# A change to a kernel

A Trainium2 kernel in raw Bass. Each change is traced through the code before it is run; then its result is given, and at the end why.

## The inputs

The reference program's inputs, by name, type and shape:

~~~text
x: float32 [4, 512, 128]
ctx_1024: float32 [4, 77, 128]
L0_ffn_gate_w: float32 [128, 8]
L0_ffn_bias: float32 [8]
L0_ffn_up_w: float32 [8, 128, 512]
L0_ffn_up_b: float32 [8, 512]
L0_ffn_down_w: float32 [8, 512, 128]
L0_ffn_down_b: float32 [8, 128]
L0_ffn_sw_up: float32 [128, 512]
L0_ffn_sb_up: float32 [512]
L0_ffn_sw_down: float32 [512, 128]
L0_ffn_sb_down: float32 [128]
~~~

## The kernel

This version passes the check below. Parts that the changes do not touch are left out, as marked.

~~~python
from contextlib import ExitStack
import concourse.bass as bass
from concourse import mybir
F32 = mybir.dt.float32
F16 = mybir.dt.float16
BF16 = mybir.dt.bfloat16
U32 = mybir.dt.uint32
ALU = mybir.AluOpType
ACT = mybir.ActivationFunctionType
AX_X = mybir.AxisListType.X
P = 128
B, S, H = 4, 512, 128
SMALL = 77
TILES = B * S // P
TPB = S // P
BLOCKS = 16
W = S // BLOCKS
STEPS = SMALL + BLOCKS - 1
LANES = B * BLOCKS
DIST_BOUNDS = 0, 4, 16, 40, STEPS
PAIRS = 2 * (W + 1)
SHIP_BOUNDS = 0, 40, 62, 86, STEPS
PER = 3
QS = -(-(SMALL + 1) // PER)
ABOVE = PER * QS - SMALL
GROUP = 32
READ_BOUNDS = 0, *((s - BLOCKS + ABOVE + 1) // PER for s in SHIP_BOUNDS[2:-1]), QS
LOW = 4 * S
LAG = 14
TERMS = 3
PAD = BLOCKS - 1
PITCH = B * S
DRAM_ROWS = SMALL + 2 * PAD + (B - 1) * BLOCKS
CHOICE_PITCH = 2 * PITCH
D_PIECES = 11
BIG = 1e30
EPS = 1e-5
E, TOP = 8, 2
I = 4 * H
NCH = I // P
SLOTS = 2
Y_SLOTS = 4
HALVES = 2
ET = 2 * P
PARTS = ET // P
TILES_EACH = B * S // ET
CAPACITY = B * S + ET
PAD_ROW = E * CAPACITY
POOL_PATH = B - 1
ROW_HOMES = 10
ROUTED = (0, TPB), (TPB, TILES)
EXPERT_TILES = (TOP * B * S + E * (ET - 1)) // ET
EARLY_BATCHES = B - 1
FULL_FIRST = -(-(TOP * EARLY_BATCHES * S - E * (ET - 1)) // ET)
WSCALE = 256.0
OUT_SCALE = 0.1
def build(nc, x, ctx_in, gate_w, gate_b, up_w, up_b, down_w, down_b, sw_up, sb_up, sw_down, sb_down, out):
    with ExitStack() as stack:
        def sb(name, shape, dt=F32):
            return stack.enter_context(nc.sbuf_tensor(name, shape, dt))
        def sem(name):
            return stack.enter_context(nc.semaphore(name))
        banks = [stack.enter_context(nc.psum_tensor(f"bank{i}", [P, 512], F32)) for i in range(8)]
        arena_a = sb("arena_a", [P, STEPS * (W + 1)])
        arena_b = sb("arena_b", [P, max((STEPS + 1) * (W + 1), (B - 1) * NCH * S // 2)])
        arena_c = sb("arena_c", [P, STEPS * (W + 1)])
        arena_d = sb("arena_d", [P, STEPS * PAIRS])
# ... lines 68 to 72 left out
        arena_g = sb("arena_g", [P, (STEPS + 1) * PAIRS])
# ... lines 74 to 109 left out
        def piece(n):
            return arena_d[:, n * I:(n + 1) * I] if n < D_PIECES else arena_g[:, (n - D_PIECES) * I:(n - D_PIECES + 1) * I]
        exits = arena_b[:, 0:PER * S].bitcast(F16).rearrange("p (k s) -> p k s", k=PER)
        def halves(arena, first, n=1):
            return arena[:, first * S // 2:(first + n) * S // 2].bitcast(F16)
        targets = [halves(arena_b, 2 * PER + k) for k in range(PER)]
# ... lines 116 to 130 left out
        up_hi = sb("up_hi", [P, (E + 1) * I], F16)
        up_lo = sb("up_lo", [P, (E + 1) * I], F16)
        down_hi = sb("down_hi", [P, (E + 1) * I], F16)
        down_lo = sb("down_lo", [P, (E + 1) * I], F16)
# ... lines 135 to 140 left out
        tile_bias = sb("tile_bias", [P, EXPERT_TILES, NCH])
# ... lines 142 to 180 left out
        tile_column = sb("tile_column", [EXPERT_TILES, 1], U32)
# ... lines 182 to 188 left out
        at_turn = arena_c[:, TILES * (H + 2):TILES * (H + 2) + EXPERT_TILES * TILES_EACH]
        def within(arena, start, shape, dt=F32):
            n = 1
            for m in shape:
                n *= m
            n = n // 2 if dt == F16 else n
            view = arena[:, start:start + n]
            view = view.bitcast(F16) if dt == F16 else view
            names = " ".join("abc"[:len(shape)])
            sizes = dict(zip("abc", shape))
            return view.rearrange(f"p ({names}) -> p {names}", **sizes), start + n
        x_flat = x_sb[:].rearrange("p n d -> p (n d)")
        result, at = within(x_flat, 0, (B, TPB, H))
        hid, at = within(arena_f, 0, (SLOTS, HALVES, I * PARTS // HALVES))
        hid_hi, at = within(arena_d, TILES * H, (SLOTS, HALVES, I * PARTS // HALVES), F16)
        shared_hi = [within(arena_b, b * NCH * S // 2, (NCH, S), F16)[0] for b in range(B - 1)]
        shared_hi.append(within(arena_f, STEPS * PAIRS - NCH * S // 2, (NCH, S), F16)[0])
        y_row, at = within(arena_d, at, (Y_SLOTS, PARTS, H))
        S_LAST = at
        xT, at = within(arena_a, TILES * P, (SLOTS, HALVES * ET), F16)
        x_row, at = within(arena_f, B * S, (ROW_HOMES, PARTS * (H + 2)))
        x_row = x_row.rearrange("p k (n d) -> p k n d", n=PARTS)
        hid_lo, at = within(arena_g, 0, (SLOTS, HALVES, I * PARTS // HALVES), F16)
        shared_g, at = within(arena_g, at, (2, S))
        shared_lo = []
        for b in range(B - 1):
            half, at = within(arena_g, at, (NCH, S), F16)
            shared_lo.append(half)
        shared_lo.append(within(arena_d, S_LAST, (NCH, S), F16)[0])
        row_and_place2, at = within(arena_c, 0, (TILES, H + 2))
        weight = row_and_place[:, :, H + 1], row_and_place2[:, :, H + 1]
        peak = sb("peak", [P, B, TPB])
        peak_eps = sb("peak_eps", [P, B, TPB])
        inv_peak = sb("inv_peak", [P, B, TPB])
        dist_dram = nc.dram_tensor("dist_dram", (DRAM_ROWS, PITCH), F32, kind="Internal")
        choice_dram = nc.dram_tensor("choice_dram", (DRAM_ROWS, CHOICE_PITCH), F16, kind="Internal")
        sorted_dram = nc.dram_tensor("sorted_dram", (PAD_ROW + ET, H + 2), F32, kind="Internal")
        expert_dram = nc.dram_tensor("expert_dram", (TOP * B * S, H), F32, kind="Internal")
# ... lines 227 to 324 left out
        xT_by_dve = sem("xT_by_dve")
        xT_by_act = sem("xT_by_act")
        up_done = sem("up_done")
        gelu_done = sem("gelu_done")
        hid_hi_ready = sem("hid_hi_ready")
        hid_ready = sem("hid_ready")
        y_done = sem("y_done")
        y_row_ready = sem("y_row_ready")
# ... lines 333 to 349 left out
        UP_BANK = 0
        XT_BANKS = 4, 7
        S_DOWN_BANKS = 2, 3
        S_UP_BANKS = 0, 1, 6, 7
        GATES_BANK = 4
        RANK_BANKS = 4, 5
        Y_BANKS = 5, 6
        SPLIT_BANKS = 5, 6
        WALK_BANK = 4
        WARM = 18
        SPARE_BANK = 4
        TERM_BANKS = 7, 4
        BOUNDS_BANK = 7
        def batch_tiles(b):
            return slice(b * TPB, (b + 1) * TPB)
        def by_batch(v):
            return v.rearrange("p (b n) -> p b n", n=TPB)
        def group_list(g):
            return list(range(g * TPB, (g + 1) * TPB))
        def skewed(dram, s0, s1):
            return bass.AP(tensor=dram, offset=(PAD + s0 - (BLOCKS - 1)) * PITCH + B * S - W,
                           ap=[[PITCH - W, LANES], [PITCH, s1 - s0], [1, W]])
        def matrix_rows(dram, r0, r1, b0=0, b1=B, c0=0, c1=S):
            return bass.AP(tensor=dram, offset=(PAD + r0 + BLOCKS * b0) * PITCH + (B - 1 - b0) * S + c0,
                           ap=[[PITCH, r1 - r0], [BLOCKS * PITCH - S, b1 - b0], [1, c1 - c0]])
        def tiles_of_yT(v, g):
            return v.rearrange("p (t c) -> p t c", c=P)[:, batch_tiles(g), :]
        def skewed_choice(s0, s1):
            return bass.AP(tensor=choice_dram, offset=(PAD + s0 - (BLOCKS - 1)) * CHOICE_PITCH + CHOICE_PITCH - 2 * W,
                           ap=[[CHOICE_PITCH - 2 * W, LANES], [CHOICE_PITCH, s1 - s0], [1, 2 * W]])
        def choice_rows(b, q0, q1):
            return bass.AP(tensor=choice_dram,
                           offset=(PAD + PER * q0 - ABOVE + BLOCKS * b) * CHOICE_PITCH + (B - 1 - b) * 2 * S,
                           ap=[[PER * CHOICE_PITCH, q1 - q0], [CHOICE_PITCH, PER], [1, 2 * S]])
        above_first = bass.AP(tensor=choice_dram, offset=(PAD - ABOVE) * CHOICE_PITCH + (B - 1) * 2 * S,
                              ap=[[BLOCKS * CHOICE_PITCH - 2 * S, B], [CHOICE_PITCH, ABOVE], [1, 2 * S]])
        def read_rows(engine, k, batches):
            q0, q1 = READ_BOUNDS[k - 1], READ_BOUNDS[k]
            for b in batches:
                engine.dma_start(row_plane[b * GROUP + q0:b * GROUP + q1, :].rearrange("q (t c) -> q t c", t=PER),
                                 choice_rows(b, q0, q1)).then_inc(rows_in, 16)
        def read_results(engine, k):
            for b in range(B):
                first = k * B * S + b * S
                engine.dma_start(by_token[k][:, b * S:(b + 1) * S].rearrange("p (n d) -> p n d", d=H),
                                 expert_dram.ap()[first:first + S, :].rearrange("(p n) d -> p n d", n=TPB)
                                 ).then_inc(by_token_in[b], 16)
        def cast_by_dve(n):
            return 3 <= n < (B - 1) * NCH and n % 3 == 0
        def casts_by_act(n):
            return sum(not cast_by_dve(k) for k in range(n + 1))
        def summed(n):
            return banks[n // TPB][:, n % TPB * H:(n % TPB + 1) * H]
# ... lines 403 to 450 left out
            def ship(k):
                s0, s1 = SHIP_BOUNDS[k], SHIP_BOUNDS[k + 1]
                sp.wait_ge(compared, s1)
                sp.dma_start(skewed_choice(s0, s1), choice[:, s0:s1].rearrange("l s a w -> l s (a w)")
                             ).then_inc(choice_out[k], 16)
# ... lines 456 to 465 left out
            def load(j, k):
                first = sp.value_load(tile_row[j:j + 1, 0:1], min_val=0, max_val=PAD_ROW)
                sp.dma_start(x_row[:, k], sorted_dram.ap()[bass.ds(first, ET), :].rearrange("(p n) d -> p n d", n=PARTS)
                             ).then_inc(x_row_in[k], 16)
            def pad(first):
                rows = sorted_dram.ap()[first, :].rearrange("(p n) d -> p n d", n=PARTS)
                sp.dma_start(rows, padding[:]).then_inc(pads_out, 16)
# ... lines 473 to 504 left out
        def _(pool):
# ... lines 506 to 580 left out
            def meet(q, column):
                group = slice(GROUP, 2 * GROUP)
                return pool.tensor_copy(met_at[group, q, :].unsqueeze(2), exits[group, :, column])
# ... lines 584 to 600 left out
            def scatter(k, t0, t1, done):
                for t in range(t0, t1):
                    if k and t % TPB == 0:
                        pool.wait_ge(second_in[t // TPB], 16)
                    elif t >= TPB and t % PARTS == 0:
                        pool.wait_ge(row_lo_by_pool, (t - TPB) // PARTS + 2)
                    src = row_and_place2 if k else row_and_place
                    pool.indirect_dma_start(
                        out=sorted_dram.ap(), in_=src[:, t, :], in_offset=None,
                        out_offset=bass.IndirectOffsetOnAxis(ap=slot[:, k, t:t + 1], axis=0)
                    ).then_inc(done, 16)
            def low_rows(t0):
                t = slice(t0, t0 + PARTS)
                pool.wait_ge(row_hi_ready, t0 // TPB + 1)
                pool.tensor_tensor(row_lo[:, t], y2[:, t, :], row_hi[:, t], ALU.subtract).then_inc(row_lo_by_pool, 1)
            pool.wait_ge(slots_ready, 1)
            scatter(0, 0, TPB, early_scattered)
# ... lines 618 to 635 left out
            for j in range(EXPERT_TILES):
                pool.wait_ge(y_row_ready, j + 1)
                for n in range(PARTS):
                    place_of = x_row[:, j % ROW_HOMES, n, H:H + 1].bitcast(U32)
# ... lines 640 to 645 left out
        def _(act):
# ... lines 647 to 654 left out
            for b in range(B + 1):
                if b < B:
                    t = batch_tiles(b)
                    act.wait_ge(var_ready, b + 1)
                    act.activation(sd[:, t], mv[:, t, 1], ACT.Sqrt, bias=eps[:]).then_inc(sd_ready, 1)
                if b:
                    act.wait_ge(yT_in_psum, b)
                    act.activation(yT[:, b - 1, :], banks[b - 1][:], ACT.Copy).then_inc(yT_ready, 1)
                    act.activation(ysqT[:, b - 1, :], banks[b - 1][:], ACT.Square).then_inc(yT_ready, 1)
            for b in range(B):
# ... lines 665 to 667 left out
            act.mul(shared_b[:], shared_b[:], WSCALE)
            act.mul(gate_ld[:], gate_ld[:], WSCALE).then_inc(scaled_ready, 1)
            act.wait_ge(biasT_in_psum, 1)
            act.activation(up_bias[:].rearrange("p e c -> p (e c)"), banks[0][:, 0:(E + 1) * NCH], ACT.Copy
                           ).then_inc(up_bias_ready, 1)
            act.wait_ge(scaled_ready, 1)
            act.activation(gate_hi[:], gate_ld[:], ACT.Copy).then_inc(small_hi, 1)
            for n in range(2 * (E + 1) + 1):
                if n < 2 * (E + 1):
# ... lines 677 to 680 left out
                if n:
                    lo = up_lo if n % 2 == 1 else down_lo
                    act.wait_ge(rest_in_psum, n)
                    act.activation(lo[:, (n - 1) // 2 * I:((n - 1) // 2 + 1) * I], banks[SPLIT_BANKS[(n - 1) % 2]][:],
                                   ACT.Copy).then_inc(halves_lo, 1)
            act.activation(minus_small[:], minus_one[0:SMALL, 0:SMALL], ACT.Copy)
            act.activation(ctx_terms[:, 0], ctx_sb[:], ACT.Copy).then_inc(terms_ready, 1)
            for k in range(1, TERMS):
                act.wait_ge(term_in_psum, k)
                act.activation(ctx_terms[:, k].rearrange("p b d -> p (b d)"), banks[TERM_BANKS[k - 1]][0:SMALL, :], ACT.Copy
                               ).then_inc(terms_ready, 1)
            for k in (2, 3):
                act.wait_ge(choice_out[k], 16)
                read_rows(act, k, range(B // 2, B))
            def keep(to, row, a, scale, done):
                act.activation(to.rearrange("p (k c) -> p k c", c=W), row_choice[:, row, :, a, :], ACT.Copy, scale=scale
                               ).then_inc(done, 1)
            act.wait_ge(rows_in, 16 * B * (len(READ_BOUNDS) - 1))
            keep(stays[0], 0, 0, 1.0, stays_ready)
            for row in range(1, PER):
                keep(lowered[row], row, 1, -LOW / 2, lowered_ready)
                keep(stays[row], row, 0, 1.0, stays_ready)
            def meet(q, column):
                group = slice(0, GROUP)
                return act.activation(met_at[group, q, :].unsqueeze(2), exits[group, :, column], ACT.Copy)
            act.wait_ge(whole_exits_ready, 1)
            walk(act, 0, meet).then_inc(walked_by_act, 1)
            def keep_sum(b):
                act.activation(x2[:, batch_tiles(b), :], banks[b][:].rearrange("p (n d) -> p n d", d=H), ACT.Copy
                               ).then_inc(x2_ready, 1)
            def deviation(g):
                t = batch_tiles(g)
                act.wait_ge(var2_ready, g + 1)
                act.activation(sd[:, t], mv[:, t, 1], ACT.Sqrt, bias=eps[:]).then_inc(sd2_ready, 1)
            def normalise(g):
                act.wait_ge(shift_ready, g + 1)
                for t in group_list(g):
                    act.activation(y2[:, t, :], summed(t), ACT.Identity, bias=shift[:, t:t + 1],
                                   scale=rstd[:, t:t + 1]).then_inc(y2_ready, 1)
            def turned_high(g):
                act.wait_ge(y2T_in_psum, g + 1)
                act.activation(tiles_of_yT(yT_hi, g), banks[4 + g][:].rearrange("p (b t) -> p b t", t=P),
                               ACT.Copy).then_inc(y2T_hi_ready, 1)
            def high_rows(g):
                act.wait_ge(y2_ready, TPB * (g + 1))
                act.activation(row_hi[:, batch_tiles(g)], y2[:, batch_tiles(g), :], ACT.Copy).then_inc(row_hi_ready, 1)
            def squash(i):
                t = slice(*ROUTED[i])
                act.wait_ge(logits_ready, i + 1)
                act.activation(score[:, t], logits[:, t], ACT.Sigmoid).then_inc(score_ready, 1)
# ... lines 731 to 750 left out
            def shared():
                def keep_down(b):
                    act.wait_ge(s_down_done, b + 1)
                    act.activation(accT[:, b * S:(b + 1) * S], banks[S_DOWN_BANKS[b % 2]][:], ACT.Identity,
                                   bias=shared_b[:]).then_inc(accT_ready, 1)
                for n in range(B * NCH):
                    act.wait_ge(s_up_done, n + 1)
                    b, c = n // NCH, n % NCH
                    if n >= 2:
                        act.wait_ge(s_hid_ready, n - 1)
                    act.activation(shared_g[:, n % 2, :], banks[S_UP_BANKS[n % len(S_UP_BANKS)]][:], ACT.Gelu,
                                   bias=up_bias[:, E, n % NCH:n % NCH + 1], scale=1.0 / WSCALE).then_inc(s_gelu_done, 1)
                    if not cast_by_dve(n):
                        act.wait_ge(s_gelu_done, n + 1)
                        act.activation(shared_hi[b][:, c, :], shared_g[:, n % 2, :], ACT.Copy).then_inc(s_hi_ready, 1)
                    if n == NCH - 1:
                        act.wait_ge(gatesT_in_psum, 1)
                        act.activation(gatesT[:], banks[GATES_BANK][:, 0:TILES * E], ACT.Copy).then_inc(gatesT_ready, 1)
                    if n % NCH == NCH - 1 and n >= 3 * NCH - 1:
                        keep_down(n // NCH - 2)
                for b in range(B - 2, B):
                    keep_down(b)
            def keep_turned(j, k):
                act.wait_ge(xT_in_psum, j + 1)
                act.activation(xT[:, k, :], banks[XT_BANKS[k]][:], ACT.Copy).then_inc(xT_by_act, 1)
            def gelu(j, k):
                for m in range(HALVES):
                    act.wait_ge(up_done, j * HALVES + (m + 1))
                    for q in range(NCH // HALVES):
                        cols = slice(q * ET, (q + 1) * ET)
                        bias = tile_bias[:, j:j + 1, m * (NCH // HALVES) + q]
                        last = act.activation(hid[:, k, m, cols], banks[UP_BANK + HALVES * k + m][:, cols], ACT.Gelu,
                                              bias=bias, scale=1.0 / WSCALE)
                    last.then_inc(gelu_done, 1)
            def y_copy(j):
                act.wait_ge(y_done, j + 1)
                if j >= Y_SLOTS:
                    act.wait_ge(y_row_out[j % Y_SLOTS], j // Y_SLOTS * (16 * PARTS))
                for n in range(PARTS):
                    last = act.activation(y_row[:, j % Y_SLOTS, n], banks[Y_BANKS[j % SLOTS]][:, n * H:(n + 1) * H],
                                          ACT.Copy, scale=x_row[:, j % ROW_HOMES, n, H + 1:H + 2])
                last.then_inc(y_row_ready, 1)
            shared()
            keep_turned(1, 1)
            act.wait_ge(tile_bias_ready, NCH)
            for j in range(EXPERT_TILES + SLOTS):
                if j >= SLOTS:
                    y_copy(j - SLOTS)
                if j < EXPERT_TILES:
                    gelu(j, j % SLOTS)
                if j + SLOTS < EXPERT_TILES and j % 2:
                    keep_turned(j + SLOTS, j % SLOTS)
            for k in range(Y_SLOTS):
                act.wait_ge(y_row_out[k], 16 * PARTS * len(range(k, EXPERT_TILES, Y_SLOTS)))
            read_results(act, 1)
            for b in range(B - 1):
                act.wait_ge(tail, 2 * b + 2)
                for n in range(TPB):
                    last = act.activation(result[:, b, n, :], summed(b * TPB + n), ACT.Copy, scale=inv_peak[:, b, n:n + 1])
                last.then_inc(scaled_by_act, 1)
        @block.tensor
        def _(pe):
            pe.wait_ge(const_ready, 1)
            pe.wait_ge(ctx_ld, 16)
            for b in range(B):
                mm = pe.transpose(banks[7][:, b * SMALL:(b + 1) * SMALL], ctx_sb[:, b, :], ident[0:SMALL, 0:SMALL])
            mm.then_inc(ctxT_in_psum, 1)
            for b in range(B + 1):
                if b < B:
                    for n in range(TPB):
                        pe.wait_ge(y_ready, b * TPB + n + 1)
                        mm = pe.transpose(banks[b][:, n * P:(n + 1) * P], y[:, b * TPB + n, :], ident[:])
                    mm.then_inc(yT_in_psum, 1)
                if b:
                    if b == 1:
# ... lines 826 to 846 left out
            for k in range(1, TERMS):
                o = banks[TERM_BANKS[k - 1]][0:SMALL, :]
                pe.matmul(o, ident[0:SMALL, 0:SMALL], ctx_sb[:].rearrange("p b d -> p (b d)"), start=True, stop=False)
                for n in range(k):
                    pe.wait_ge(terms_ready, n + 1)
                    mm = pe.matmul(o, minus_small[:], ctx_terms[:, n].rearrange("p b d -> p (b d)"), start=False,
                                   stop=n == k - 1)
                mm.then_inc(term_in_psum, 1)
            pe.wait_ge(up_bias_ready, 1)
            for b in range(B):
                pe.matmul(banks[b][:], ident[:], x_sb[:, batch_tiles(b), :].rearrange("p n d -> p (n d)"),
                          start=True, stop=False)
            def meet(q, column):
                return pe.matmul(banks[WALK_BANK][:, q * PER:(q + 1) * PER], minus_one[:], exits[:, :, column],
                                 start=True, stop=True)
# ... lines 862 to 866 left out
            for end in range(2):
                o = banks[BOUNDS_BANK][0:SMALL, end * B:(end + 1) * B]
                for k in range(PER):
                    first = 2 + end + ABOVE - k
                    mm = pe.matmul(o, own_row[:, 0, first:first + SMALL], met_batch[:, k, :], start=k == 0,
                                   stop=k == PER - 1)
            mm.then_inc(bounds_in_psum, 1)
            def add_rows(g):
                if g == POOL_PATH:
                    pe.wait_ge(path_by_pool, 1)
                else:
                    pe.wait_ge(on_path_ready, g + 1)
                for n in range(TPB):
                    for k in reversed(range(TERMS)):
                        mm = pe.matmul(summed(g * TPB + n), on_path[:, g, n * P:(n + 1) * P], ctx_terms[:, k, g, :],
                                       start=False, stop=n == TPB - 1 and k == 0)
                mm.then_inc(added_in_psum, 1)
            def turn_batch(g):
                for b, t in enumerate(group_list(g)):
                    pe.wait_ge(y2_ready, t + 1)
                    mm = pe.transpose(banks[4 + g][:, b * P:(b + 1) * P], y2[:, t, :], ident[:])
                mm.then_inc(y2T_in_psum, 1)
            def ask_gate(g):
                pe.wait_ge(y2T_lo_ready, g + 1)
                for n, t in enumerate(group_list(g)):
                    cols = slice(t * P, (t + 1) * P)
                    o = banks[4 + g][:, n * E:(n + 1) * E]
                    pe.matmul(o, yT_hi[:, cols], gate_hi[:], start=True, stop=False)
                    pe.matmul(o, yT_hi[:, cols], gate_lo[:], start=False, stop=False)
                    mm = pe.matmul(o, yT_lo[:, cols], gate_hi[:], start=False, stop=True)
                mm.then_inc(logits_in_psum, 1)
            def count_rows(i):
                t0, t1 = ROUTED[i]
                n = E * (t1 - t0)
                pe.wait_ge(picked_ready, i + 1)
                chosen = picked[:, t0:t1].rearrange("p n e -> p e n")
                o = banks[RANK_BANKS[i]]
                pe.matmul(o[:, 0:n], not_earlier[:], chosen, start=True, stop=True)
                pe.matmul(o[:, n:2 * n], ones16[:], chosen, start=True, stop=True).then_inc(ranks_in_psum, 1)
            for g in range(B):
                add_rows(g)
# ... lines 908 to 917 left out
            pe.wait_ge(halves_lo, 2 * (E + 1))
            def three_passes(o, a_hi, a_lo, b_hi, b_lo, start, stop):
                pe.matmul(o, a_hi, b_hi, start=start, stop=False)
                pe.matmul(o, a_hi, b_lo, start=False, stop=False)
                return pe.matmul(o, a_lo, b_hi, start=False, stop=stop)
            def shared_up(b, c):
                n = b * NCH + c
                if n < 2:
                    pe.wait_ge(x2_ready, n + 1)
                elif n >= len(S_UP_BANKS):
                    pe.wait_ge(s_gelu_done, n - len(S_UP_BANKS) + 1)
                w = slice(E * I + c * P, E * I + (c + 1) * P)
                t = slice(b * S, (b + 1) * S)
                three_passes(banks[S_UP_BANKS[n % len(S_UP_BANKS)]][:], up_hi[:, w], up_lo[:, w], yT_hi[:, t], yT_lo[:, t],
                             True, True).then_inc(s_up_done, 1)
            def shared_down(b):
                if b == B - 1:
                    pe.wait_ge(s_hid_ready, b * NCH + 1)
                    for c in range(WARM):
                        pe.matmul(banks[GATES_BANK][:], up_hi[:, 0:P], up_hi[:, 0:S], start=True, stop=True)
                pe.wait_ge(s_hid_ready, (b + 1) * NCH)
                pe.wait_ge(x2_ready, B)
                if b >= 2:
                    pe.wait_ge(accT_ready, b - 1)
                o = banks[S_DOWN_BANKS[b % 2]][:]
                for c in range(NCH):
                    w = slice(E * I + c * P, E * I + (c + 1) * P)
                    mm = three_passes(o, down_hi[:, w], down_lo[:, w], shared_hi[b][:, c, :], shared_lo[b][:, c, :],
                                      c == 0, c == NCH - 1)
                mm.then_inc(s_down_done, 1)
            def shared():
                for b in range(B + 2):
                    if b < B:
                        for c in range(NCH):
                            shared_up(b, c)
                            if b == 0 and c == 1:
                                count_rows(1)
                    if b == 0:
                        pe.wait_ge(gates_ready, 1)
                        pe.transpose(banks[GATES_BANK][:, 0:TILES * E], gates[:].rearrange("p n e -> p (n e)"), ident[:]
                                     ).then_inc(gatesT_in_psum, 1)
                    if b >= 2:
                        shared_down(b - 2)
            column_reg = [pe.alloc_register(f"column{k}") for k in range(SLOTS)]
            def turn(j, k):
                home = j % ROW_HOMES
                pe.wait_ge(x_row_in[home], (j // ROW_HOMES + 1) * 16)
                for half in range(HALVES):
                    for n in range(PARTS):
                        mm = pe.matmul(banks[XT_BANKS[k]][:, half * ET + n * P:half * ET + (n + 1) * P],
                                       x_row[:, home, n, half * H // 2:(half + 1) * H // 2].bitcast(F16), ident16[:],
                                       start=True, stop=True)
                mm.then_inc(xT_in_psum, 1)
            def up(j, k):
                pe.reg_load(column_reg[k], tile_column[j:j + 1, 0:1])
                first = pe.snap(column_reg[k], min_val=0, max_val=(E - 1) * I)
                pe.wait_ge(xT_by_act if j % 2 else xT_by_dve, j // 2 + 1)
                for m in range(HALVES):
                    for q in range(NCH // HALVES):
                        c = m * (NCH // HALVES) + q
                        o = banks[UP_BANK + HALVES * k + m][:, q * ET:(q + 1) * ET]
                        w = bass.ds(first + c * P, P)
                        mm = three_passes(o, up_hi[:, w], up_lo[:, w], xT[:, k, 0:ET], xT[:, k, ET:2 * ET], True, True)
                    mm.then_inc(up_done, 1)
            def down(j, k):
                first = pe.snap(column_reg[k], min_val=0, max_val=(E - 1) * I)
                for n in range(PARTS):
                    for c in range(NCH):
                        if n == 0 and c % (NCH // HALVES) == 0:
                            pe.wait_ge(hid_ready, j * HALVES + c // (NCH // HALVES) + 1)
                        w = bass.ds(first + c * P, P)
                        m, q = c // (NCH // HALVES), c % (NCH // HALVES)
                        h = slice(q * ET + n * P, q * ET + (n + 1) * P)
                        mm = three_passes(banks[Y_BANKS[k]][:, n * H:(n + 1) * H], hid_hi[:, k, m, h], hid_lo[:, k, m, h],
                                          down_hi[:, w], down_lo[:, w], c == 0, c == NCH - 1)
                mm.then_inc(y_done, 1)
            shared()
            for j in range(SLOTS):
                turn(j, j)
            for j in range(EXPERT_TILES + SLOTS):
                if j >= SLOTS:
                    down(j - SLOTS, j % SLOTS)
                if j == 1:
                    pe.wait_ge(accT_ready, B)
                if j < EXPERT_TILES:
                    up(j, j % SLOTS)
                if j + SLOTS < EXPERT_TILES:
                    turn(j + SLOTS, j % SLOTS)
            pe.wait_ge(gelu_done, EXPERT_TILES * HALVES)
            pe.wait_ge(gatesT_ready, 1)
            pe.wait_ge(bias_in, 16 * TILES)
            for b in range(B):
                pe.matmul(banks[b][:], gatesT[:], bias_of_tile[:, b * S:(b + 1) * S], start=True, stop=False)
                for t in group_list(b):
                    pe.matmul(summed(t), accT[:, t * P:(t + 1) * P], ident[:], start=False, stop=False)
            for b in range(B - 1):
                pe.matmul(banks[SPARE_BANK][:], ident[:], accT[:, b * S:(b + 1) * S], start=True, stop=True)
            for b in range(B):
                pe.wait_ge(by_token_in[b], 16 * TOP)
                for k in range(TOP):
                    mm = pe.matmul(banks[b][:], ident[:], by_token[k][:, b * S:(b + 1) * S], start=False,
                                   stop=k == TOP - 1)
                mm.then_inc(total_in_psum, 1)
        @block.vector
        def _(dve):
            def norm_stats(src, tiles, done, stats_sem, var_sem):
                for n in tiles:
                    ins = dve.bn_stats(stats[:, n, :], src(n))
                ins.then_inc(stats_sem, 1)
                dve.wait_ge(stats_sem, done + 1)
                for n in tiles:
                    ins = dve.bn_aggr(mv[:, n, :], stats[:, n, :])
                ins.then_inc(var_sem, 1)
            def norm_apply(src, b, sd_sem, rstd_sem, y_sem):
                t = batch_tiles(b)
                dve.wait_ge(sd_sem, b + 1)
                dve.reciprocal(rstd[:, t], sd[:, t]).then_inc(rstd_sem, 1)
                dve.wait_ge(rstd_sem, b + 1)
                for n in range(b * TPB, (b + 1) * TPB):
                    ins = dve.tensor_scalar(y[:, n, :], src[:, n, :], mv[:, n, 0:1], rstd[:, n:n + 1],
                                            ALU.subtract, ALU.mult)
                    if y_sem is y_ready:
                        ins.then_inc(y_sem, 1)
                if y_sem is not y_ready:
                    ins.then_inc(y_sem, 1)
# ... lines 1043 to 1079 left out
            def lift(row, src, to, done):
                dve.wait_ge(lowered_ready, row)
                dve.tensor_tensor(below, src, lowered[row], ALU.add).then_inc(table_step, 1)
                dve.wait_ge(table_step, done + 1)
                dve.tensor_tensor(below[:, 1:S], below[:, 1:S], src[:, 0:S - 1], ALU.max).then_inc(table_step, 1)
                dve.wait_ge(table_step, done + 2)
                dve.wait_ge(stays_ready, row + 1)
                return dve.tensor_tensor_scan(to, stays[row], below, 0.0, ALU.mult, ALU.min)
            def aim(row):
                return dve.tensor_tensor(targets[row].rearrange("p (k c) -> p k c", c=W),
                                         columns[:].rearrange("p (k c) -> p k c", c=W), row_choice[:, row, :, 1, :],
                                         ALU.subtract)
            def leave(row, to):
                return dve.tensor_tensor_scan(to, stays[row], targets[row], 0.0, ALU.mult, ALU.min)
# ... lines 1094 to 1131 left out
            for q in reversed(range(QS)):
                last = dve.tensor_copy(met_at[group, q, :].unsqueeze(2), exits[group, :, at[QS - 1 - q]])
            last.then_inc(met_step, 1)
            dve.wait_ge(met_step, 1)
            def own(group):
                return own_q[group, 0, :].unsqueeze(1).to_broadcast([group.stop - group.start, PER, QS])
# ... lines 1138 to 1153 left out
            def hold(b):
                dve.tensor_scalar(held[:, b], columns[0:SMALL], bounds[:, 0, b:b + 1], bounds[:, 1, b:b + 1],
                                  ALU.max, ALU.min).then_inc(held_ready, 1)
            def trace(b):
                dve.wait_ge(held_ready, b + 1)
                dve.tensor_tensor(on_path[:, b], held[:, b], columns[0:SMALL], ALU.is_equal).then_inc(on_path_ready, 1)
            def first_stats(g):
                dve.wait_ge(added_in_psum, g + 1)
                for t in group_list(g)[:2]:
                    dve.bn_stats(stats[:, t, :], summed(t))
            def rest_stats(g):
                for t in group_list(g)[2:]:
                    ins = dve.bn_stats(stats[:, t, :], summed(t))
                ins.then_inc(stats2_ready, 1)
                dve.wait_ge(stats2_ready, g + 1)
                for t in group_list(g):
                    ins = dve.bn_aggr(mv[:, t, :], stats[:, t, :])
                ins.then_inc(var2_ready, 1)
            def spread(g):
                t = batch_tiles(g)
                dve.wait_ge(sd2_ready, g + 1)
                dve.reciprocal(rstd[:, t], sd[:, t]).then_inc(rstd2_ready, 1)
                dve.wait_ge(rstd2_ready, g + 1)
                dve.scalar_tensor_tensor(shift[:, t], mv[:, t, 0], -1.0, rstd[:, t], ALU.mult, ALU.mult
                                         ).then_inc(shift_ready, 1)
            def turned_low(g):
                dve.wait_ge(y2T_hi_ready, g + 1)
                dve.tensor_tensor(tiles_of_yT(yT_lo, g), banks[4 + g][:].rearrange("p (b t) -> p b t", t=P),
                                  tiles_of_yT(yT_hi, g), ALU.subtract).then_inc(y2T_lo_ready, 1)
            def per_tile(v):
                return v.unsqueeze(2).to_broadcast([P, v.shape[1], E])
            def each_tile(v, n):
                return v.unsqueeze(2).to_broadcast([P, E, n])
            steps = [0]
            def routed(ins, meanwhile=None):
                steps[0] += 1
                ins.then_inc(route, 1)
                if meanwhile:
                    meanwhile()
                dve.wait_ge(route, steps[0])
            def flat(v):
                return v.rearrange("p n e -> p (n e)")
            def keep_logits(g):
                t = batch_tiles(g)
                dve.wait_ge(logits_in_psum, g + 1)
                return dve.scalar_tensor_tensor(
                    logits[:, t], banks[4 + g][:, 0:TPB * E].rearrange("p (n e) -> p n e", e=E), 1.0 / WSCALE,
                    gate_b_sb[:].unsqueeze(1).to_broadcast([P, TPB, E]), ALU.mult, ALU.add)
# ... lines 1202 to 1269 left out
            def shared_half(n):
                b, c = n // NCH, n % NCH
                if cast_by_dve(n):
                    dve.wait_ge(s_gelu_done, n + 1)
                    dve.tensor_copy(shared_hi[b][:, c, :], shared_g[:, n % 2, :]).then_inc(s_hi_by_dve, 1)
                    dve.wait_ge(s_hi_by_dve, n // 3)
                else:
                    dve.wait_ge(s_hi_ready, casts_by_act(n))
                dve.tensor_tensor(shared_lo[b][:, c, :], shared_g[:, n % 2, :], shared_hi[b][:, c, :], ALU.subtract
                                  ).then_inc(s_hid_ready, 1)
            def every_tile(v):
                return v.unsqueeze(1).to_broadcast([P, EXPERT_TILES, E])
            def all_of(v):
                return v[:].rearrange("p e i -> p (e i)")
# ... lines 1284 to 1311 left out
            with nc.allow_low_precision(reason="one whole number and zeros"):
                dve.tensor_reduce(tile_column[:], found2[rows], AX_X, ALU.add).then_inc(table_ready, 1)
                routed(dve.tensor_reduce(tile_row_f[:], found[rows], AX_X, ALU.add))
            dve.tensor_scalar(tile_row[:], tile_row_f[:], float(PAD_ROW), None, ALU.add).then_inc(table_ready, 1)
# ... lines 1316 to 1323 left out
                    shared_half(9 + e // 2)
            shared_half(12)
            dve.wait_ge(up_bias_ready, 1)
            for c in range(NCH):
                routed(dve.tensor_tensor(biased[:], of_expert[:], every_tile(up_bias[:, 0:E, c]), ALU.mult))
                ins = dve.tensor_reduce(tile_bias[:, :, c], biased[:], AX_X, ALU.add)
                ins.then_inc(tile_bias_ready, 1)
                dve.wait_ge(tile_bias_ready, c + 1)
                if c < NCH - 1:
                    shared_half(13 + c)
            def keep_turned(j, k):
                dve.wait_ge(xT_in_psum, j + 1)
                dve.tensor_copy(xT[:, k, :], banks[XT_BANKS[k]][:]).then_inc(xT_by_dve, 1)
            def hid_halves(j, k):
                for m in range(HALVES):
                    dve.wait_ge(gelu_done, j * HALVES + (m + 1))
                    dve.tensor_copy(hid_hi[:, k, m, :], hid[:, k, m, :]).then_inc(hid_hi_ready, 1)
                    dve.wait_ge(hid_hi_ready, j * HALVES + (m + 1))
                    dve.tensor_tensor(hid_lo[:, k, m, :], hid[:, k, m, :], hid_hi[:, k, m, :], ALU.subtract
                                      ).then_inc(hid_ready, 1)
            keep_turned(0, 0)
            dve.memset(bias_of_tile, 0.0).then_inc(bias_cleared, 1)
            for j in range(EXPERT_TILES):
                hid_halves(j, j % SLOTS)
                if j + SLOTS < EXPERT_TILES and j % 2 == 0:
                    keep_turned(j + SLOTS, j % SLOTS)
            def find_peak(b):
                dve.wait_ge(total_in_psum, b + 1)
                dve.tensor_reduce(peak[:, b, :], banks[b][:].rearrange("p (n d) -> p n d", d=H), AX_X, ALU.max,
                                  apply_absolute_value=True).then_inc(peak_ready, 1)
                dve.wait_ge(peak_ready, b + 1)
                dve.tensor_scalar(peak_eps[:, b, :], peak[:, b, :], 1e-6 * WSCALE / OUT_SCALE, None, ALU.add
                                  ).then_inc(tail, 1)
                dve.wait_ge(tail, 2 * b + 1)
                dve.reciprocal(inv_peak[:, b, :], peak_eps[:, b, :]).then_inc(tail, 1)
            def add_x2(b):
                dve.wait_ge(scaled_by_act, b + 1)
                dve.tensor_tensor(result[:, b], result[:, b], x2[:, batch_tiles(b), :], ALU.add).then_inc(result_ready, 1)
            def scale_and_add(b):
                dve.wait_ge(tail, 2 * b + 2)
                for n in range(TPB):
                    last = dve.scalar_tensor_tensor(result[:, b, n, :], summed(b * TPB + n), inv_peak[:, b, n:n + 1],
                                                    x2[:, b * TPB + n, :], ALU.mult, ALU.add)
                last.then_inc(result_ready, 1)
            for b in range(B):
                find_peak(b)
# ... lines 1370 to 1372 left out
_INS = ["x", "ctx_1024"] + ["L0_ffn_" + n for n in ("gate_w", "bias", "up_w", "up_b", "down_w", "down_b",
                                                   "sw_up", "sb_up", "sw_down", "sb_down")]
def kernel(**inputs):
# ... lines 1376 to 1380 left out
    for name in _INS:
        a = np.ascontiguousarray(inputs[name])
        arrays[f"in_{name}"] = a
        args.append(nc.dram_tensor(f"in_{name}", a.shape, mybir.dt.from_np(a.dtype), kind="ExternalInput").ap())
    args.append(nc.dram_tensor("out_0", (B, S, H), F32, kind="ExternalOutput").ap())
# ... lines 1386 to 1389 left out
~~~

## The check

Each version is built for the chip and then run in the instruction-level simulator with its race detector on. The run must end, and the outputs must be finite and agree with the reference within bounds. A version can fail by a data race, a semaphore race, a deadlock, NaN or inf, wrong values, a read of memory that it has not written, or a refusal by the build. The simulator fills memory that was never written with NaN and refuses most reads of bytes that still belong to an earlier tile.

## Change 1, to the kernel above

~~~diff
--- before.py
+++ after.py
@@ -39,6 +39,7 @@
 I = 4 * H
 NCH = I // P
 SLOTS = 2
+HOMES = 3
 Y_SLOTS = 4
 HALVES = 2
 ET = 2 * P
@@ -200,15 +201,15 @@
         x_flat = x_sb[:].rearrange("p n d -> p (n d)")
         result, at = within(x_flat, 0, (B, TPB, H))
         hid, at = within(arena_f, 0, (SLOTS, HALVES, I * PARTS // HALVES))
-        hid_hi, at = within(arena_d, TILES * H, (SLOTS, HALVES, I * PARTS // HALVES), F16)
+        hid_hi, at = within(arena_d, TILES * H, (HOMES, HALVES, I * PARTS // HALVES), F16)
         shared_hi = [within(arena_b, b * NCH * S // 2, (NCH, S), F16)[0] for b in range(B - 1)]
         shared_hi.append(within(arena_f, STEPS * PAIRS - NCH * S // 2, (NCH, S), F16)[0])
         y_row, at = within(arena_d, at, (Y_SLOTS, PARTS, H))
         S_LAST = at
-        xT, at = within(arena_a, TILES * P, (SLOTS, HALVES * ET), F16)
+        xT, at = within(arena_a, TILES * P, (HOMES, HALVES * ET), F16)
         x_row, at = within(arena_f, B * S, (ROW_HOMES, PARTS * (H + 2)))
         x_row = x_row.rearrange("p k (n d) -> p k n d", n=PARTS)
-        hid_lo, at = within(arena_g, 0, (SLOTS, HALVES, I * PARTS // HALVES), F16)
+        hid_lo, at = within(arena_g, 0, (HOMES, HALVES, I * PARTS // HALVES), F16)
         shared_g, at = within(arena_g, at, (2, S))
         shared_lo = []
         for b in range(B - 1):
@@ -772,7 +773,7 @@
                     keep_down(b)
             def keep_turned(j, k):
                 act.wait_ge(xT_in_psum, j + 1)
-                act.activation(xT[:, k, :], banks[XT_BANKS[k]][:], ACT.Copy).then_inc(xT_by_act, 1)
+                act.activation(xT[:, j % HOMES, :], banks[XT_BANKS[k]][:], ACT.Copy).then_inc(xT_by_act, 1)
             def gelu(j, k):
                 for m in range(HALVES):
                     act.wait_ge(up_done, j * HALVES + (m + 1))
@@ -794,10 +795,10 @@
             keep_turned(1, 1)
             act.wait_ge(tile_bias_ready, NCH)
             for j in range(EXPERT_TILES + SLOTS):
+                if j < EXPERT_TILES:
+                    gelu(j, j % SLOTS)
                 if j >= SLOTS:
                     y_copy(j - SLOTS)
-                if j < EXPERT_TILES:
-                    gelu(j, j % SLOTS)
                 if j + SLOTS < EXPERT_TILES and j % 2:
                     keep_turned(j + SLOTS, j % SLOTS)
             for k in range(Y_SLOTS):
@@ -958,7 +959,9 @@
                                      ).then_inc(gatesT_in_psum, 1)
                     if b >= 2:
                         shared_down(b - 2)
-            column_reg = [pe.alloc_register(f"column{k}") for k in range(SLOTS)]
+            column_reg = [pe.alloc_register(f"column{i}") for i in range(HOMES)]
+            def column(j):
+                return pe.snap(column_reg[j % HOMES], min_val=0, max_val=(E - 1) * I)
             def turn(j, k):
                 home = j % ROW_HOMES
                 pe.wait_ge(x_row_in[home], (j // ROW_HOMES + 1) * 16)
@@ -968,41 +971,46 @@
                                        x_row[:, home, n, half * H // 2:(half + 1) * H // 2].bitcast(F16), ident16[:],
                                        start=True, stop=True)
                 mm.then_inc(xT_in_psum, 1)
-            def up(j, k):
-                pe.reg_load(column_reg[k], tile_column[j:j + 1, 0:1])
-                first = pe.snap(column_reg[k], min_val=0, max_val=(E - 1) * I)
-                pe.wait_ge(xT_by_act if j % 2 else xT_by_dve, j // 2 + 1)
-                for m in range(HALVES):
-                    for q in range(NCH // HALVES):
-                        c = m * (NCH // HALVES) + q
-                        o = banks[UP_BANK + HALVES * k + m][:, q * ET:(q + 1) * ET]
-                        w = bass.ds(first + c * P, P)
-                        mm = three_passes(o, up_hi[:, w], up_lo[:, w], xT[:, k, 0:ET], xT[:, k, ET:2 * ET], True, True)
+            def up_part(j, c):
+                k, x = j % SLOTS, xT[:, j % HOMES]
+                m, q = c // (NCH // HALVES), c % (NCH // HALVES)
+                o = banks[UP_BANK + HALVES * k + m][:, q * ET:(q + 1) * ET]
+                w = bass.ds(column(j) + c * P, P)
+                mm = three_passes(o, up_hi[:, w], up_lo[:, w], x[:, 0:ET], x[:, ET:2 * ET], True, True)
+                if q == NCH // HALVES - 1:
                     mm.then_inc(up_done, 1)
-            def down(j, k):
-                first = pe.snap(column_reg[k], min_val=0, max_val=(E - 1) * I)
-                for n in range(PARTS):
-                    for c in range(NCH):
-                        if n == 0 and c % (NCH // HALVES) == 0:
-                            pe.wait_ge(hid_ready, j * HALVES + c // (NCH // HALVES) + 1)
-                        w = bass.ds(first + c * P, P)
-                        m, q = c // (NCH // HALVES), c % (NCH // HALVES)
-                        h = slice(q * ET + n * P, q * ET + (n + 1) * P)
-                        mm = three_passes(banks[Y_BANKS[k]][:, n * H:(n + 1) * H], hid_hi[:, k, m, h], hid_lo[:, k, m, h],
-                                          down_hi[:, w], down_lo[:, w], c == 0, c == NCH - 1)
-                mm.then_inc(y_done, 1)
+            def down_part(j, s):
+                k, i = j % SLOTS, j % HOMES
+                n, m = s // HALVES, s % HALVES
+                if s == 0 and j >= SLOTS:
+                    pe.wait_ge(y_row_ready, j - SLOTS + 1)
+                if n == 0:
+                    pe.wait_ge(hid_ready, j * HALVES + m + 1)
+                for q in range(NCH // HALVES):
+                    c = m * (NCH // HALVES) + q
+                    w = bass.ds(column(j) + c * P, P)
+                    h = slice(q * ET + n * P, q * ET + (n + 1) * P)
+                    mm = three_passes(banks[Y_BANKS[k]][:, n * H:(n + 1) * H], hid_hi[:, i, m, h], hid_lo[:, i, m, h],
+                                      down_hi[:, w], down_lo[:, w], c == 0, c == NCH - 1)
+                if s == NCH - 1:
+                    mm.then_inc(y_done, 1)
             shared()
             for j in range(SLOTS):
                 turn(j, j)
             for j in range(EXPERT_TILES + SLOTS):
-                if j >= SLOTS:
-                    down(j - SLOTS, j % SLOTS)
                 if j == 1:
                     pe.wait_ge(accT_ready, B)
                 if j < EXPERT_TILES:
-                    up(j, j % SLOTS)
-                if j + SLOTS < EXPERT_TILES:
-                    turn(j + SLOTS, j % SLOTS)
+                    pe.reg_load(column_reg[j % HOMES], tile_column[j:j + 1, 0:1])
+                for s in range(NCH):
+                    if j >= SLOTS:
+                        down_part(j - SLOTS, s)
+                    if j < EXPERT_TILES:
+                        if s == 0:
+                            pe.wait_ge(xT_by_act if j % 2 else xT_by_dve, j // 2 + 1)
+                        up_part(j, s)
+                    if s == NCH // HALVES - 1 and j + SLOTS < EXPERT_TILES:
+                        turn(j + SLOTS, j % SLOTS)
             pe.wait_ge(gelu_done, EXPERT_TILES * HALVES)
             pe.wait_ge(gatesT_ready, 1)
             pe.wait_ge(bias_in, 16 * TILES)
@@ -1333,20 +1341,21 @@
                     shared_half(13 + c)
             def keep_turned(j, k):
                 dve.wait_ge(xT_in_psum, j + 1)
-                dve.tensor_copy(xT[:, k, :], banks[XT_BANKS[k]][:]).then_inc(xT_by_dve, 1)
+                dve.tensor_copy(xT[:, j % HOMES, :], banks[XT_BANKS[k]][:]).then_inc(xT_by_dve, 1)
             def hid_halves(j, k):
+                i = j % HOMES
                 for m in range(HALVES):
                     dve.wait_ge(gelu_done, j * HALVES + (m + 1))
-                    dve.tensor_copy(hid_hi[:, k, m, :], hid[:, k, m, :]).then_inc(hid_hi_ready, 1)
+                    dve.tensor_copy(hid_hi[:, i, m, :], hid[:, k, m, :]).then_inc(hid_hi_ready, 1)
                     dve.wait_ge(hid_hi_ready, j * HALVES + (m + 1))
-                    dve.tensor_tensor(hid_lo[:, k, m, :], hid[:, k, m, :], hid_hi[:, k, m, :], ALU.subtract
+                    dve.tensor_tensor(hid_lo[:, i, m, :], hid[:, k, m, :], hid_hi[:, i, m, :], ALU.subtract
                                       ).then_inc(hid_ready, 1)
             keep_turned(0, 0)
             dve.memset(bias_of_tile, 0.0).then_inc(bias_cleared, 1)
             for j in range(EXPERT_TILES):
-                hid_halves(j, j % SLOTS)
                 if j + SLOTS < EXPERT_TILES and j % 2 == 0:
                     keep_turned(j + SLOTS, j % SLOTS)
+                hid_halves(j, j % SLOTS)
             def find_peak(b):
                 dve.wait_ge(total_in_psum, b + 1)
                 dve.tensor_reduce(peak[:, b, :], banks[b][:].rearrange("p (n d) -> p n d", d=H), AX_X, ALU.max,
~~~

### Trace

**Step 1. Hunks in order.**
- `HOMES = 3` is a new constant.
- `hid_hi` (arena_d), `xT` (arena_a) and `hid_lo` (arena_g) go from 2 homes to 3. `y_row`, `S_LAST`, `shared_g` and `shared_lo` shift after them.
- ACT `keep_turned` writes `xT[:, j % HOMES]`.
- ACT loop: `gelu(j)` now precedes `y_copy(j - 2)`.
- PE: three `column_reg`, and `column(j)` snaps at each use.
- PE: `up` and `down` become `up_part` and `down_part`, with a new wait on `y_row_ready`.
- PE loop: down(j-2) and up(j) alternate in four parts, with `turn(j+2)` after part 1.
- DVE: `hid_halves` writes home `j % HOMES`, and `keep_turned(j+2)` now precedes `hid_halves(j)`.

**Step 2. Do the larger views fit?** EXPERT_TILES = (4096 + 8·255)//256 = 23, and STEPS = 92. Figures are in 4-byte words per partition.
- arena_d holds 92·66 = 6072. `hid_hi` is 3·2·512/2 = 1536 words at 2048..3584, `y_row` runs to 4608 and `shared_lo[3]` to 5632.
- arena_a holds 92·33 = 3036. `xT` is 3·512/2 = 768 words, 2048..2816.
- arena_g holds 93·66 = 6138. `hid_lo` ends at 1536, `shared_g` at 2560 and three `shared_lo` halves at 5632.

All are inside their arenas, and no new SBUF tensor appears. The printed views in each arena remain disjoint, apart from the early weight pieces. Other views of these arenas sit in left-out lines and are not guessed at.

**Step 3. Are the shifted words still in early use?** `piece(10)` covers arena_d 5120..5632, which `shared_lo[3]` now reaches. Printed code makes PE wait `halves_lo, 2 * (E + 1)` before the shared stage, and the low halves follow the split of every piece. `shared_half` follows the shared matmuls through `s_gelu_done`. Pieces in arena_g end at 7·512 = 3584 if there are 18, and the same wait covers them.

**Step 4. Can a register be overwritten too soon?** In iteration j, `reg_load(column_reg[j % HOMES])` runs before down(j-2). At j = 2 it loads register 2, while down(0) uses register 0. At j = 3 it loads register 0, and down(1) uses register 1; down(0) was issued in iteration 2. At j = 24 nothing is loaded, and down(22) uses register 1, loaded at j = 22. Each use takes a fresh `snap`, so no value survives a rewrite. The first `reg_load` still follows `turn(0)` and `turn(1)`, just as before.

**Step 5. Up banks.** Tile j uses banks 2k and 2k+1. Could up(2) overwrite bank 0 while gelu(0) reads it? Iteration 2, s=0: `down_part(0,0)` waits `hid_ready` 1, which follows gelu(0) m=0; then `up_part(2,0)` writes bank 0. s=1: n=0, m=1, wait 2. Bank 1 is first written at s=2, after that. In the last up, j = 22, `down_part(20,0)` waits 41 and `down_part(20,1)` waits 42, the same relation. For j = 0 and 1 there is no down. Banks 2 and 3 in iteration 1 still follow `accT_ready, B`, and banks 0 and 1 follow `xT_by_dve`, which DVE raises after its shared halves.

**Step 6. Accumulation with interleaving.** The Trainium skill says a starting matmul clears the bits of its whole bank in the quadrants written. `down_part` s=0 runs c=0,1 for n=0, s=1 runs c=2,3; n=1 starts at s=2. So within bank 5 or 6 one group closes before the next opens. Between these parts PE writes only banks 0-3 (up) and 4 or 7 (turn). Up groups open and close inside one part. No partial sum is lost.

**Step 7. Y banks.** The order used to be that y_copy preceded gelu on ACT; that order is now gone. What keeps down(2) off bank 5 while y_copy(0) reads it? `pe.wait_ge(y_row_ready, j - SLOTS + 1)` with j=2 waits 1, raised by the last activation of y_copy(0). For j=22 it waits 21, which is y_copy(20). That closes it. `y_row_ready` has a single incrementing engine, in order, so the value has one meaning.

**Step 8. XT banks.** `turn(j+2)` writes XT_BANKS[k] at s=1 of iteration j. Tile j's copy out of that bank must be finished: at s=0 PE already waited `xT_by_act` or `xT_by_dve` for `j // 2 + 1`. For j=0 that is `xT_by_dve` 1; for j=1, `xT_by_act` 1; for j=20, `xT_by_dve` 11, and tiles 0,2,…,20 are eleven copies. Correct.

**Step 9. Reuse of homes.** `keep_turned(3)` writes xT home 0, last read by up(0). It waits `xT_in_psum` 4, from turn(3) in iteration 1, after all of up(0); the Trainium skill states that matmuls start and complete in program order. An earlier writer on the other engine is ordered too, since PE waited on its copy. `hid_halves(3)` writes home 0, last read by down(0), iteration 2. It waits `gelu_done` 7, after `up_part(3,1)` in iteration 3. With two homes, hid_halves(2) would have met down(0) still running; with three it does not. Home 2 of each buffer is written by tile 2 before up(2) or down(2) reads it.

`hid` keeps two slots: gelu(2) m=0 needs `up_part(2,1)`, behind `down_part(0,1)`'s `hid_ready` 2, so DVE has finished both halves of tile 0.

**Step 10. Deadlock over the new orders.**
- DVE at j=0 waits for turn(2) first. PE reaches it after up parts 0 and 1 of tile 0, needing only xT 0, accT nothing yet, and x_row 2. Then hid_halves(0) proceeds.
- DVE at j=8 waits turn(10): PE needs down(6) parts 0 and 1, hence `hid_ready` 14 (DVE iteration 6, done) and `y_row_ready` 5 (y_copy(4), ACT iteration 6). x_row 10 reuses home 0, whose tile 0 was copied in ACT iteration 2. SP's waits are left out.
- ACT at j: gelu(j) needs up parts through 3, behind down(j-2) parts through 3, which need y_copy(j-4) in ACT iteration j-2. No cycle. y_copy(j-2) then finds `y_done` nearly there.
- Tail: PE iterations 23, 24 run down(21), down(22), waiting `y_row_ready` 20 and 21, raised in ACT iterations 21 and 22.

**Step 11. Tail.** PE waits `gelu_done` 46 before reusing banks 0-3. SPARE_BANK 4 was last read by `keep_turned(22)`, waited for by up(22). `read_results(act, 1)` still follows all `y_row_out` waits, hence all downs.

**Step 12. Weighing.** No fault is found in the printed lines. The riskiest new access is down writing a Y bank after the ACT reorder, closed by the `y_row_ready` wait; the next is home reuse, closed by three homes and PE's program order. What remains is an unseen view in arena_a 2560..2816, or in the shifted parts of arena_d and arena_g. The forecast is a pass.

Verdict before the run: it passes the check (chance of passing: 80 in 100).

### Result

The version passed the check. It also gave the right result on a Trainium2 chip.

## Why change 1 passed

A near version failed with a data race:

~~~text
PsumBankConflict: PSUM bank conflict (core 0): Activation READ(bank0) and the earlier PE WRITE(bank0) both use PSUM bank 0, partitions 0-31, and nothing orders them: the earlier instruction is PE instruction #351 and engine Activation is only synchronized with PE instructions through #348.
Prior Instruction I-3238 :  PE Matmult out=[dt.float32@bank0_set+256:[[512, 128], [1, 256]]] in=[dt.float16@arena_a_set+4096:[[6072, 128], [1, 256]], dt.float16@up_lo_set:R[PE_tmp_3236][[4608, 128], [1, 128]]] start_tensor_calc=False stop_tensor_calc=True tile_size=(128, 128) tile_position=(0, 0)  update:S[up_done]++1
[cut]
~~~

From that version to this one:

~~~diff
--- before.py
+++ after.py
@@ -776,12 +776,12 @@
                 act.activation(xT[:, j % HOMES, :], banks[XT_BANKS[k]][:], ACT.Copy).then_inc(xT_by_act, 1)
             def gelu(j, k):
-                for c in range(NCH):
-                    m, q = c // (NCH // HALVES), c % (NCH // HALVES)
-                    cols = slice(q * ET, (q + 1) * ET)
-                    act.wait_ge(up_done, j * NCH + c + 1)
-                    last = act.activation(hid[:, k, m, cols], banks[UP_BANK + HALVES * k + m][:, cols], ACT.Gelu,
-                                          bias=tile_bias[:, j:j + 1, c], scale=1.0 / WSCALE)
-                    if q == NCH // HALVES - 1:
-                        last.then_inc(gelu_done, 1)
+                for m in range(HALVES):
+                    act.wait_ge(up_done, j * HALVES + (m + 1))
+                    for q in range(NCH // HALVES):
+                        cols = slice(q * ET, (q + 1) * ET)
+                        bias = tile_bias[:, j:j + 1, m * (NCH // HALVES) + q]
+                        last = act.activation(hid[:, k, m, cols], banks[UP_BANK + HALVES * k + m][:, cols], ACT.Gelu,
+                                              bias=bias, scale=1.0 / WSCALE)
+                    last.then_inc(gelu_done, 1)
             def y_copy(j):
                 act.wait_ge(y_done, j + 1)
@@ -977,6 +977,7 @@
                 o = banks[UP_BANK + HALVES * k + m][:, q * ET:(q + 1) * ET]
                 w = bass.ds(column(j) + c * P, P)
-                three_passes(o, up_hi[:, w], up_lo[:, w], x[:, 0:ET], x[:, ET:2 * ET], True, True
-                             ).then_inc(up_done, 1)
+                mm = three_passes(o, up_hi[:, w], up_lo[:, w], x[:, 0:ET], x[:, ET:2 * ET], True, True)
+                if q == NCH // HALVES - 1:
+                    mm.then_inc(up_done, 1)
             def down_part(j, s):
                 k, i = j % SLOTS, j % HOMES
~~~

The place that could most easily break is a tile's own up bank while it is half filled. Chunks q = 0 and q = 1 share one PSUM bank: `o = banks[UP_BANK + HALVES * k + m][:, q * ET:(q + 1) * ET]`. The new `up_part` runs them in separate calls, from tile 2 on with `down_part` between, so reading early is tempting.

The near version did so: `up_done` rose after each chunk, and `gelu` waited `j * NCH + c + 1`. ACT could then read columns 0-255 of bank 0 while PE wrote 256-511. The message names that write, `bank0_set+256`, PE instruction #351, with Activation synchronized only through #348. One chunk is three matmuls, so #348 is likely the end of q = 0 and #351 the third pass of q = 1. The ACT read is likely the q = 0 Gelu.

The deciding rule is the Trainium skill's PSUM page: two engines may not use one bank and quadrant at once, even at disjoint columns. The message applies the same rule to bank 0, partitions 0-31.

In the passing version `if q == NCH // HALVES - 1:` guards `mm.then_inc(up_done, 1)`, and `gelu` waits `up_done, j * HALVES + (m + 1)`, so both chunks have landed before ACT reads. The unchanged kernel had the same count, with its increment after the q loop.

The trace in hindsight. The forecast was right. Step 7 closed the largest order that the change removed, with `y_row_ready`, and step 9 closed home reuse. The trace never asked whether `gelu` could read a bank while `up_part` still filled its second half: step 5 tested only later writes over up banks that an earlier tile or the shared stage had used, and step 9 used gelu's wait for `up_part(2,1)` only to order `hid`. That is the risk the near version shows. Step 3 rested on left-out lines for the piece count ("if there are 18"), and step 10 set SP's waits aside. The open doubt over unseen views in arena_a 2560..2816 and the shifted parts of arena_d and arena_g met no fault in the simulator, and the chip result was also right.

To carry over. When a change splits the matmuls that fill one PSUM bank into interleaved parts, check that the other engine's wait covers the bank's last part before it reads, because another engine's read of finished columns still collides with writes to the rest of that bank and quadrant.
